# A change to a kernel

A Trainium2 kernel in raw Bass. Each change is traced through the code before it is run; then its result is given, and at the end why.

## The inputs

From the reference program:

~~~python
kernel_name = 'mk_early_fusion_embed_d2_tok_img768_r4_f64e65'
~~~

The reference program's inputs, by name, type and shape:

~~~text
x: float32 [8, 2, 128, 128]
x_txt: int32 [8, 128]
mask_BS_i2_0: int32 [8, 128]
L0_tok_proj_w: float32 [192, 512]
L0_tok_proj_b: float32 [192]
L0_tok_pos_emb: float32 [1, 64, 192]
L0_txt_token_table: float32 [8000, 192]
L0_txt_segm_table: float32 [3, 192]
L0_attn_W_biv: float32 [192, 192]
L0_attn_b_biv: float32 [192]
L0_attn_W_decay: float32 [1, 192]
L0_attn_b_decay: float32 [1]
L0_attn_W_in: float32 [192, 192]
L0_attn_b_in: float32 [192]
L0_ffn_router_w: float32 [192, 8]
L0_ffn_router_b: float32 [8]
L0_ffn_w1: float32 [8, 192, 288]
L0_ffn_b1: float32 [8, 288]
L0_ffn_w2: float32 [8, 288, 192]
L0_ffn_b2: float32 [8, 192]
L1_attn_qkv_w: float32 [576, 192]
L1_attn_proj_w: float32 [192, 192]
L1_attn_proj_b: float32 [192]
L1_ffn_ln_gamma: float32 [192]
L1_ffn_ln_beta: float32 [192]
L1_ffn_router_w: float32 [192, 8]
L1_ffn_w1: float32 [8, 192, 768]
L1_ffn_w2: float32 [8, 768, 192]
~~~

## The kernel

This version passes the check below. Parts that the changes do not touch are left out, as marked.

~~~python
from contextlib import ExitStack
import numpy as np
import concourse.bass as bass
from concourse import mybir
F32 = mybir.dt.float32
BF16 = mybir.dt.bfloat16
I32 = mybir.dt.int32
U32 = mybir.dt.uint32
ALU = mybir.AluOpType
ACT = mybir.ActivationFunctionType
AX = mybir.AxisListType.X
P = 128
B, NPATCH, NTXT, D = 8, 64, 128, 192
T = NPATCH + NTXT
NTOK = B * T
NJ = NTOK // P
NPJ = B * NPATCH // P
KC = 96
NK = D // KC
PD = 512
VOCAB, NSEG = 8000, 3
NB = D // 3
NCH = 4
NE = 8
TOPK = 2
NA = TOPK * NJ
NT = NTOK * TOPK // P + NE - 1
HID0, HID1 = 288, 768
HC0, HC1 = 96, 128
NK3 = D // 64
HALF1 = HID1 // 2
W1R = NK3 * HALF1
NH, HD = 12, 16
ROWS = NTOK + P
NPAD = 8
OROWS = NTOK + NPAD * P
EPS = 1e-5
TCH = 64
NCHUNK = T // TCH
PBLK = (8,) * 7
PAIRS = sum(PBLK)
PAIR0 = T - 2 * PAIRS
RING = 4
NWARM = 12
YRING = 8
NV = 2
C1 = 3.140625
C2 = np.pi - C1
MAGIC = 1.5 * 2.0 ** 23
C_ID, C_IOTA, C_MASK = 0, P, 2 * P
KV = KC + KC // HD
C_THR = C_MASK + KV
C_RST = C_THR + NJ
C_TOK = C_RST + NE * NJ
C_PAD = C_TOK + NA
C_PADQ = C_PAD + 1
C_EPS, C_HPI, C_PART, C_MAGIC = C_PADQ + 32, C_PADQ + 33, C_PADQ + 34, C_PADQ + 35
C_EPS2 = C_MAGIC + 2
C_TOK1 = C_EPS2 + 1
C_LAND = C_TOK1 + NA
C_PAD1 = C_LAND + 32
NCON0 = C_PAD1 + 32
C_TRI, C_ONE = NCON0, NCON0 + P
NCONST = NCON0 + 2 * P
LANDED = [16 * (sum(1 for n in range(NT) if n % YRING == (i - 1) % YRING) + (i - 1) // YRING + 1) if i else 16
          for i in range(32)]
# ... lines 67 to 72 stand in the diff
        def sb(name, shape, dt=F32):
            return ctx.enter_context(nc.sbuf_tensor(name, shape, dt))
        def sem(name):
            return ctx.enter_context(nc.semaphore(name))
        class Chain:
            def __init__(self, eng, s):
                self.eng, self.sem, self.n = eng, s, 0
            def __call__(self, ins):
                self.n += 1
                ins.then_inc(self.sem, 1)
                self.eng.wait_ge(self.sem, self.n)
        DX = D + 64
        D2 = DX + TOPK
        xd = [nc.dram_tensor(f"xn_rows{l}", [ROWS, w], F32, kind="Internal").ap() for l, w in enumerate((D, D2))]
        ybuf = nc.dram_tensor("expert_rows", [TOPK * NTOK + 32 * P, D], F32, kind="Internal").ap()
        con = sb("con", [P, NCONST])
        ident = con[:, C_ID:C_ID + P]
        iota = con[:, C_IOTA:C_IOTA + P]
        sinpos = sb("sinpos", [P, D])
        segid = sb("segid", [NSEG, 2])
        bp = sb("bp", [P, 2, D])
        h = sb("h", [P, NJ, D])
        xn = sb("xn", [P, NJ, D])
        a1 = sb("a1", [P, NJ, D])
        xT = sb("xT", [P, NK, NTOK])
        st = sb("st", [P, NJ, 6])
        mv = sb("mv", [P, NJ, 2])
        std = sb("std", [P, NJ])
        rstd = sb("rstd", [P, NJ])
        nmr = sb("nmr", [P, NJ])
        ids = sb("ids", [P, B], I32)
        ids2 = sb("ids2", [P, B], I32)
        segt = sb("segt", [NSEG, D])
        wst = sb("wst", [KC + 1, NK, 4, P])
        rw0 = sb("rw0", [KC + 1, NK, NE])
        rsum = sb("rsum", [P, 2, NE])
        corr = sb("corr", [P, NJ, NE])
        rw1 = sb("rw1", [KC + 1, NK, NE])
        rwg = sb("rwg", [KC, NK, NE])
        z = sb("z", [P, 3, NH])
        gb = sb("gb", [KC, 3, NK])
        sd2 = sb("sd2", [P, 2, NJ])
        rs2 = sb("rs2", [P, 2, NJ])
        nm2 = sb("nm2", [P, 2, NJ])
        onep = sb("onep", [P, NJ])
        lgx = sb("lgx", [P, NJ, NE])
        base = sb("base", [P, NJ, NE])
        gb2 = sb("gb2", [P, 2, NK3])
        prw = sb("prw", [KC + 1, NK, DL])
        lgs = sb("lgs", [P, NJ, NE])
        mx = sb("mx", [P, NJ, 8])
        ix = sb("ix", [P, NJ, 8], U32)
        ex = sb("ex", [P, NJ, NE + 2])
        idxf = sb("idxf", [P, NJ, 2])
        oh = sb("oh", [P, 2, NJ, NE])
        msk = sb("msk", [P, 2, NE, NJ])
# ... lines 129 to 211 left out
        xT3 = carve(reg1, NJ * D).rearrange("p (q n) -> p q n", n=3 * P)
        qkvw = carve(reg1, 3 * WQ).rearrange("p (v n) -> p v n", v=3)
# ... lines 214 to 223 left out
        kb = carve(reg2, NJ * D).rearrange("p (j n) -> p j n", j=NJ)
        vb = carve(reg2, NJ * NK * KV).rearrange("p (j n) -> p j n", n=KV)
        vb4 = vb.rearrange("p (j a) n -> p j a n", a=NK)
# ... lines 227 to 245 left out
        psum = ctx.enter_context(nc.psum_tensor("bank", [P, 8 * 512], F32))
        bank = [psum[:, 512 * i:512 * (i + 1)] for i in range(8)]
        two_banks = [psum[:, 1024 * i:1024 * (i + 1)].rearrange("p (s c) -> p s c", s=2) for i in range(4)]
# ... lines 249 to 288 left out
        kv_mm = sem("kv_mm"); k_ev = sem("k_ev"); v_ev = sem("v_ev"); q_mm = sem("q_mm"); q_ev = sem("q_ev")
# ... lines 290 to 292 left out
        res_done = sem("res_done"); l3_ev = sem("l3_ev")
# ... lines 294 to 325 left out
        def ln_cols(n, g):
            if n == 3:
                return slice(*ACC[g])
            if n == 2:
                return slice(GROUPS[2][g][0], GROUPS[2][g][-1] + 1)
            m = len(GROUPS[n][0])
            return slice(m * g, m * g + m)
# ... lines 333 to 355 left out
        def turns_of(act, link, c):
# ... lines 357 to 361 left out
            nc.scalar.activation(S.nn[:, 0], S.yy[:, 0], ACT.Copy, scale=-C1)
            nc.scalar.activation(S.nn[:, 1], S.yy[:, 0], ACT.Copy, scale=-C2).then_inc(turns_ready, 1)
# ... lines 364 to 385 left out
        def load_acc(eng, p):
# ... lines 387 to 389 left out
            for g, ab in enumerate(ACC):
                js = slice(*ab)
                eng.dma_start(buf[:, js, :], rows[:, js, :]).then_inc(acc_ld[g], 16)
        @block.sync
        def _(sp):
            sp.dma_start(projT, x["projT"].rearrange("(k p) n -> p k n", p=P)).then_inc(ld_patch, 16)
            for q in range(2):
                ts = slice(q * PD // 2, (q + 1) * PD // 2)
# ... lines 398 to 408 left out
            for k in range(NK):
                rows = slice(k * KC, (k + 1) * KC)
# ... lines 411 to 429 left out
            for g in range(3):
                js = slice(4 * g, 4 * g + 4)
                sp.wait_ge(xn_ready, NJ + 4 * g + 4)
                sp.dma_start(tok_rows(xd[0])[:, js, :], xn[:, js, :]).then_inc(xd_written, 16)
            sp.dma_start(qkvw[:, 0, :], x["qkvT"][0:P, :]).then_inc(ld_attn, 16)
            sp.dma_start(qkvw[:, 1, :], x["qkvT"][D - P:D, :]).then_inc(ld_attn, 16)
            sp.dma_start(qkvw[0:64, 2, :], x["qkvT"][P:D, :]).then_inc(ld_attn, 16)
            sp.dma_start(qkvw[64:P, 2, :], x["qkvT"][0:64, :]).then_inc(ld_attn, 16)
# ... lines 438 to 459 left out
        def _(pool):
# ... lines 461 to 500 left out
            link(G.tensor_tensor(lgx[:, NPJ:NJ, :], lgx[:, NPJ:NJ, :], std[:, NPJ:NJ].unsqueeze(2).to_broadcast(t8),
# ... lines 502 to 505 left out
            G.tensor_tensor(basew[:, :, 0, :].rearrange("p t (a e) -> p a t e", a=2),
                            base[:, NPJ:NJ, :].rearrange(two, a=2), lgx[:, NPJ:NJ, :].rearrange(two, a=2),
# ... lines 508 to 580 left out
            for i in range(NBP):
                c = slice(3 * i, 3 * i + 3)
# ... lines 583 to 593 left out
        def _(act):
# ... lines 595 to 611 left out
            def ln_norm(n, g, src):
                act.wait_ge(rstd_ready, ln_sem(n, g))
                if n == 2 and g == 0:
# ... lines 615 to 617 left out
                    link(nc.scalar.activation(nmr[:, 0:4], nmr[:, 0:4], ACT.Copy, scale=-1.0))
# ... lines 619 to 626 left out
            def keep_decay(n, ps, t0, t1):
                act.wait_ge(proj_mm, n)
                nc.scalar.activation(dec[:, :, t0:t1], ps, ACT.Tanh, scale=0.5).then_inc(ev_act, 1)
            def keep_injection(n, cc, ps, t0, t1):
                act.wait_ge(proj_mm, n)
                nc.scalar.activation(Mt[:, t0:t1, :, cc, 3].rearrange("p t a -> p a t"), ps, ACT.Copy).then_inc(ev_act, 1)
# ... lines 633 to 636 left out
            def xt_evac(q):
                act.wait_ge(xt_psum, q + 1)
                col = 256 * (q % NPAIR)
                nc.scalar.activation(xT[0:KC, :, col:col + 256],
                                     bank[q % 2][0:KC, :].rearrange("p (k t) -> p k t", k=NK),
                                     ACT.Copy).then_inc(xT_ready, 1)
# ... lines 643 to 672 left out
            nc.scalar.activation(negI, ident, ACT.Copy, scale=-1.0)
            nc.scalar.activation(halfI, ident, ACT.Copy, scale=-0.5).then_inc(neg_ready, 1)
            for cc in range(3):
                act.wait_ge(proj_mm, 8 + cc)
                nc.scalar.activation(biv[:, cc, :, NPATCH:T], text(BIV_BANK[cc]), ACT.Copy).then_inc(ev_biv, 1)
# ... lines 678 to 697 left out
            nc.scalar.activation(lgx[:, NPJ:NJ, :], bank[0][:, 0:n].rearrange("p (j e) -> p j e", e=NE), ACT.Copy)
            nc.scalar.activation(rsum[:, :, :], bank[0][:, n:n + 2 * NE].rearrange("p (v e) -> p v e", v=2),
                                 ACT.Copy).then_inc(rsum_ready, 1)
# ... lines 701 to 703 left out
            def keep_diagonal(c):
                act.wait_ge(asm_mm, 4 * (c - 1) + 1)
                nc.scalar.activation(entries(c, slice(0, 6, 5)),
                                     bank[4][:, :].rearrange("p (e a t) -> p e a t", e=2, a=NCH), ACT.Copy)
                nc.scalar.activation(entries(c, slice(10, 11)),
                                     bank[7][:, 0:U].rearrange("p (e a t) -> p e a t", e=1, a=NCH),
                                     ACT.Copy).then_inc(diag_ev, 1)
            def keep_pairs(b):
                act.wait_ge(pair_mm, b + 1)
                nc.scalar.activation(comp[b].rearrange("p i a r c -> p (i a r c)"), bank[PAIR_BANK[b]][:, 0:48 * PBLK[b]],
                                     ACT.Copy).then_inc(pair_ready, 1)
            def keep_off(c):
                for r, (bk, sl) in enumerate(((5, slice(1, 5, 3)), (6, slice(6, 10, 3)), (4, slice(2, 9, 6)))):
# ... lines 717 to 719 left out
                    nc.scalar.activation(entries(c, sl), bank[bk][:, :].rearrange("p (e a t) -> p e a t", e=2, a=NCH),
                                         ACT.Copy).then_inc(off_ev, 1)
# ... lines 722 to 724 left out
            def keep_states(g):
# ... lines 726 to 730 left out
                if g + 1 < NGRP:
                    nc.scalar.activation(hist[:, SLOTS * g + 1:end + 1].rearrange(along),
                                         ring[g % 2].rearrange(along), ACT.Copy).then_inc(hist_copied, 1)
                else:
                    act.wait_ge(odd_mult, 1)
                    nc.scalar.activation(hist[:, SLOTS * g + 2:end + 1:2].rearrange(along),
                                         ring[g % 2][:, 1:SLOTS:2].rearrange(along), ACT.Copy).then_inc(hist_copied, 1)
# ... lines 738 to 766 left out
                        last = nc.scalar.activation(oneA[:, a, :], iotab[:, :], ACT.Abs, bias=slf[:, 2, a:a + 1],
                                                    scale=-1.0)
                    link(last)
                    nc.scalar.activation(oneA[:, a0:a1_, :], oneA[:, a0:a1_, :], ACT.Relu,
                                         bias=con[:, C_ONE:C_ONE + 1], scale=-1.0).then_inc(oneS_ready, 1)
            def experts(l, func, hid):
                def nonlin(i, p):
                    act.wait_ge(g1_mm, l * NT + i + 1)
                    if hid == HID0:
                        nc.scalar.activation(hact2[:, p, 0:hid], bank[2 + p][:, 0:hid], func).then_inc(act_done, 1)
                    else:
                        half = hid // 2
                        nc.scalar.activation(hT2[:, p, 0:half], bank[2 + 2 * p][:, 0:half], func)
                        nc.scalar.activation(hT2[:, p, half:hid], bank[3 + 2 * p][:, 0:half],
                                             func).then_inc(act_done, 1)
                def copy_w1(i, p):
                    e = act.value_load(et[0:1, i:i + 1], min_val=0, max_val=NE - 1)
                    nc.scalar.activation(w1r[:, p, W1R // 2:W1R],
                                         w1b.rearrange("p e f -> p (e f)")[:, bass.ds(e * W1R + W1R // 2, W1R // 2)],
                                         ACT.Copy).then_inc(w1r_act, 1)
                    return e
                def copy_w2(i, p, e):
                    if i >= 2:
                        act.wait_ge(g2_mm, l * NT + i - 1)
                    nc.scalar.activation(w2r[:, p, :],
                                         w2b.rearrange("p e c n -> p (e c n)")[:, bass.ds(e * W2R, W2R)],
                                         ACT.Copy).then_inc(w2r_act, 1)
                nc.scalar.activation(scr[:, :], con[:, C_ONE:C_ONE + 1], func)
                act.wait_ge(route_done, l + 1)
                if l:
                    act.wait_ge(ld_ffn1, 16 * 4 * NE)
                    e0 = copy_w1(0, 0)
                    e1 = copy_w1(1, 1)
                    copy_w2(0, 0, e0)
                nonlin(0, 0)
                if l:
                    copy_w2(1, 1, e1)
                for i in range(NT):
                    if l and i + 2 < NT:
                        e = copy_w1(i + 2, i % 2)
                    if i + 1 < NT:
                        nonlin(i + 1, (i + 1) % 2)
                    if l and i + 2 < NT:
                        copy_w2(i + 2, i % 2, e)
            for ch in range(NCH):
                act.wait_ge(back_mm, 3 + ch)
                nc.scalar.activation(h[:, NPJ + ch:NPJ + ch + 5:4, :].rearrange("p a (n c) -> p a c n", c=3),
                                     bank[TB[ch]][:, 0:3 * LW].rearrange("p (c w) -> p c w", c=3)[:, :, 0:P].rearrange(
                                         "p c (a n) -> p a c n", a=2), ACT.Copy).then_inc(h_added, 1)
            ln_std(2, 1)
            ln_norm(2, 1, h)
            act.wait_ge(ex_in, 1)
            nc.scalar.activation(ex[:, :, :], ex[:, :, :], ACT.Exp).then_inc(ex_out, 1)
            route_share(0)
            experts(0, ACT.Gelu, HID0)
            load_acc(act, 1)
            def xt3_evac(q):
# ... lines 824 to 836 stand in the diff
                ln_norm(3, q, h)
                xt3_evac(q)
            for g in range(1, 3):
                ln_std(3, g + 1)
                ln_norm(3, g + 1, h)
                v_evac(g - 1)
                xt3_evac(2 * g)
                xt3_evac(2 * g + 1)
            v_evac(2)
            def att_evac(i):
                act.wait_ge(at_mm, i + 1)
                t = NPJ + 2 * i
                nc.scalar.activation(attT[0:KC, :, t * P:(t + 2) * P],
                                     bank[5][0:KC, :].rearrange("p (g t) -> p g t", g=NK), ACT.Copy).then_inc(at_ev, 1)
                nc.scalar.activation(attT[0:KC, :, i * P:(i + 1) * P],
                                     bank[6][0:KC, 0:2 * P].rearrange("p (g t) -> p g t", g=NK),
                                     ACT.Copy).then_inc(at_ev, 1)
            att_evac(0)
            att_evac(1)
            ln_std(4, 0)
            norm5(0)
            att_evac(2)
            ln_std(4, 1)
            norm5(1)
            att_evac(3)
            ln_std(4, 2)
            norm5(2)
            ln_std(4, 3)
            act.wait_ge(pr_read, 1)
            i, t = NBP - 1, NPJ + 2 * (NBP - 1)
            b0, b1 = (bank[n] for n in PR_BANK[i])
            nc.scalar.activation(h[:, i, :], b0[:, 0:D], ACT.Copy)
            link(nc.scalar.activation(h[:, t:t + 2, :], b1[:, 0:2 * DL].rearrange("p (j n) -> p j n", j=2)[:, :, 0:D],
                                      ACT.Copy))
            norm5(3)
            act.wait_ge(ex_in, 2)
            nc.scalar.activation(ex[:, :, :], ex[:, :, :], ACT.Exp).then_inc(ex_out, 1)
            route_share(1)
            experts(1, ACT.Silu, HID1)
        @block.vector
        def _(dve):
            link = Chain(dve, dve_self)
            V = nc.vector
            V.memset(xT[KC:KC + 1, 1, :], 1.0)
            V.memset(xTs[KC:KC + 1, :, 1, :], 1.0).then_inc(ones_ready, 1)
            dve.wait_ge(ld_ids, 16)
            link(V.tensor_scalar(ids2[:, :], ids[:, :], 0, VOCAB, ALU.is_lt, ALU.mult))
            link(V.tensor_tensor(ids2[:, :], ids[:, :], ids2[:, :], ALU.add))
            V.tensor_scalar(ids2[:, :], ids2[:, :], 0, VOCAB - 1, ALU.max, ALU.min).then_inc(ids_ready, 1)
            dve.wait_ge(ld_lab, 16)
            link(V.tensor_scalar(lab2, lab, 0, NSEG, ALU.is_lt, ALU.mult))
            link(V.tensor_tensor(lab3, lab, lab2, ALU.add))
            link(V.tensor_scalar(lab2, lab3, 0, NSEG - 1, ALU.max, ALU.min))
            dve.wait_ge(ld_segid, 16)
            V.tensor_scalar(ohl, lab2, segid[:, 0:1], None, ALU.is_equal).then_inc(ohl_ready, 1)
            dve.wait_ge(ld_pos, 48)
# ... lines 893 to 935 left out
            def add_tokens(q):
                dve.wait_ge(gath[q], 32)
                dve.wait_ge(seg_ev, q + 1)
                js = slice(NPJ + 2 * q, NPJ + 2 * q + 2)
# ... lines 940 to 985 left out
            V.tensor_tensor(entries(0, slice(0, 11, 5)), setB.trig, S.th[:, 0:1].to_broadcast(b3), ALU.add)
# ... lines 987 to 998 left out
            def product(t, entries, s, half):
                ch = slice(2 * half, 2 * half + 2)
# ... lines 1001 to 1005 left out
            def total(t, entries, s, half):
                ch = slice(2 * half, 2 * half + 2)
# ... lines 1008 to 1066 left out
            def route(l):
                b12, b8 = [P, NJ, NE], [P, NE, NJ]
                dve.wait_ge(zero_done, 16 * 4)
                if l == 0:
# ... lines 1071 to 1079 left out
                    norm_logits(slice(0, NPJ), bank[LG_BANK][:, 0:4 * NE].rearrange("p (j e) -> p j e", e=NE))
                    top_two(range(NPJ), False)
                    tc = slice(NPJ, NJ)
# ... lines 1083 to 1191 left out
            def experts(l, hid, hc):
                nhc = hid // hc
                def evac_x(i, p):
# ... lines 1195 to 1198 left out
                    else:
                        dst = xT64[:, p, :, :].rearrange("p k (s t) -> p k s t", s=2)
                        src = two_banks[X_BANKS[i == 1]]
# ... lines 1202 to 1220 left out
                    if i >= YRING:
                        dve.wait_ge(scat[s], 16 * turns(l, i, YRING))
                    if l == 0:
                        V.tensor_copy(ys[:, s, :], bank[6 + i % 2][:, 0:D]).then_inc(y_ev, 1)
                    else:
                        y0, y1 = (bank[b][:, 0:D] for b in Y_BANKS[i == NT - 1])
                        link(V.tensor_scalar(ys[:, s, :], y0, gs[:, i:i + 1], None, ALU.mult))
                        V.scalar_tensor_tensor(out=ys[:, s, :], in0=y1, scalar=gs[:, i:i + 1],
                                               in1=ys[:, s, :], op0=ALU.mult, op1=ALU.add).then_inc(y_ev, 1)
                if l:
                    dve.wait_ge(ld_ffn1, 16 * 4 * NE)
                for p in range(2):
                    if l:
                        copy_w(p, p)
                    evac_x(p, p)
                if l == 0:
                    evac_x(2, 0)
                    for i in range(NT):
                        if i + 3 < NT:
                            evac_x(i + 3, (i + 1) % 2)
                        evac_h(i, i % 2)
                        if i >= 1:
                            evac_y(i - 1)
                    evac_y(NT - 1)
                    return
                for i in range(NT):
                    if i + 2 < NT:
                        evac_x(i + 2, i % 2)
                        copy_w(i + 2, i % 2)
                    evac_y(i)
            route(0)
            V.memset(hTs[KC:KC + 1, :, 0:3 * P], 1.0)
            experts(0, HID0, HC0)
            V.tensor_scalar(xTs[0:KC, 0, 0, :], con[0:KC, C_ONE:C_ONE + P], gb[:, 1, 0:1], None, ALU.mult)
            V.tensor_scalar(xTs[0:KC, 0, 1, :], con[0:KC, C_ONE:C_ONE + P], gb[:, 1, 1:2], None, ALU.mult)
            for k in range(NK):
                V.tensor_scalar(xTs[0:KC, 1, k, :], con[0:KC, C_ONE:C_ONE + P], gb[:, 2, k:k + 1], None, ALU.mult)
                V.tensor_scalar(rwg[:, k, :], rw1[0:KC, k, :], gb[:, 0, k:k + 1], None, ALU.mult)
            dve.wait_ge(ld_attn, 16 * 8)
            for v in range(3):
                ins = V.tensor_scalar(qkvw[:, v, 3 * D:3 * D + NE], qkvw[:, v, 3 * D:3 * D + NE],
                                      qkvw[:, v, WQ - 1:WQ], None, ALU.mult)
            ins.then_inc(bb_ready, 1)
            V.tensor_copy(colb[:, :], con[:, C_TOK1:C_TOK1 + NA])
            dve.wait_ge(bias_mm, 1)
            V.tensor_copy(rsum[:, :, :], bank[7][:, 0:2 * NE].rearrange("p (v e) -> p v e", v=2))
            V.tensor_copy(prw[0:KC, :, D:DL], bank[7][0:KC, 3 * NE:5 * NE].rearrange("p (m e) -> p m e", m=NK))
            V.tensor_copy(prw[KC:KC + 1, 1, D:DL], bank[7][KC:KC + 1, 2 * NE:3 * NE]).then_inc(rwg_ready, 1)
            for g, ab in enumerate(ACC):
                dve.wait_ge(acc_ld[g], 16 * 2)
                for k, y in ((0, xn), (1, a1)):
                    for j in range(*ab):
                        ins = V.scalar_tensor_tensor(out=h[:, j, :], in0=y[:, j, :], scalar=gate[:, k, j:j + 1],
                                                     in1=h[:, j, :], op0=ALU.mult, op1=ALU.add)
                    link(ins)
                    if g and k == 0:
# ... lines 1277 to 1286 stand in the diff
                qv = qT[:, :, 512 * g:512 * g + 512].rearrange("p m (r a t) -> p m r a t", r=2, a=2)
                for a in range(2):
                    V.tensor_scalar(qv[:, :, :, a], bank[6 + a][0:KC, :].rearrange("p (m r t) -> p m r t", m=2, r=2),
                                    0.0, float(HD) ** -0.5, ALU.max, ALU.add).then_inc(q_ev, 1)
            def state(i):
                dve.wait_ge(st_mm, i + 1)
                if i >= 2:
                    dve.wait_ge(nd_mm, i - 1)
                for a in range(2):
                    ins = V.tensor_tensor(kvm[:, i % 2, 2 * a:2 * a + 2],
                                          bank[a][0:KC, 0:2 * KV].rearrange("p (g n) -> p g n", g=NK),
                                          con[0:KC, C_MASK:C_MASK + KV].unsqueeze(1).to_broadcast([KC, NK, KV]),
                                          ALU.mult)
                ins.then_inc(st_ev, 1)
            def ratio(i):
                dve.wait_ge(nd_mm, i + 1)
                txt = bank[2][:, 0:4 * KV].rearrange("p (a n) -> p a n", a=4)
                pat = bank[3][:, 0:2 * KV].rearrange("p (a n) -> p a n", a=2)
                hg = KC // HD
                zz = z[:, :, :].rearrange("p j (a n) -> p (j a) n", n=hg)
                V.tensor_scalar(zz[:, 2:6], txt[:, :, KC:KV], 1e-6, None, ALU.add)
                link(V.tensor_scalar(zz[:, 0:2], pat[:, :, KC:KV], 1e-6, None, ALU.add))
                link(V.reciprocal(z[:, :, :], z[:, :, :]))
                t = NPJ + 2 * i
                for lo, n, ps, dst in ((0, 2, pat, att[:, i:i + 1, :]), (2, 4, txt, att[:, t:t + 2, :])):
                    V.tensor_tensor(dst.rearrange("p j (a n e) -> p (j a) n e", n=hg, e=HD),
                                    ps[:, :, 0:KC].rearrange("p a (n e) -> p a n e", e=HD),
                                    zz[:, lo:lo + n].unsqueeze(3).to_broadcast([P, n, hg, HD]),
                                    ALU.mult).then_inc(att_ready, 1)
                dve.wait_ge(att_ready, 2 * i + 2)
            texts = "p (i v) e -> p i v e"
            def before_att():
                dve.wait_ge(l3_ev, 6)
                bt, lt, ct = (t[:, :, :].rearrange(texts, v=3)[:, :, 1:3] for t in (base, lgx, corr))
                four, eight = [P, 4, NE], [P, 4, 2, NE]
                V.tensor_tensor(base[:, 0:NJ:3, :], lgx[:, 0:NJ:3, :],
                                std[:, 0:NPJ].unsqueeze(2).to_broadcast(four), ALU.mult)
                V.tensor_tensor(corr[:, 0:NJ:3, :], rsum[:, 0:1, :].to_broadcast(four),
                                mv[:, 0:NPJ, 0:1].to_broadcast(four), ALU.mult)
                V.tensor_tensor(bt, lt, std[:, NPJ:NJ].rearrange("p (i a) -> p i a", a=2).unsqueeze(3).to_broadcast(eight),
                                ALU.mult)
                link(V.tensor_tensor(ct, rsum[:, 0:1, :].unsqueeze(1).to_broadcast(eight),
                                     mv[:, NPJ:NJ, 0:1].rearrange("p (i a) e -> p i a e", a=2).to_broadcast(eight),
                                     ALU.mult))
                link(V.tensor_tensor(base[:, :, :], base[:, :, :], corr[:, :, :], ALU.add))
                dve.sem_inc(base1_ready, 1)
            def add_att(i):
                dve.wait_ge(pr_mm, i + 1)
                t = NPJ + 2 * i
                b0, b1 = (bank[n] for n in PR_BANK[i])
                txt = b1[:, 0:2 * DL].rearrange("p (j n) -> p j n", j=2)
                V.tensor_tensor(h[:, i, :], h[:, i, :], b0[:, 0:D], ALU.add)
                V.tensor_tensor(lgs[:, 3 * i, :], b0[:, D:DL], base[:, 3 * i, :], ALU.add).then_inc(h_ready, 1)
                V.tensor_tensor(h[:, t:t + 2, :], h[:, t:t + 2, :], txt[:, :, 0:D], ALU.add)
                V.tensor_tensor(lgs[:, 3 * i + 1:3 * i + 3, :], txt[:, :, D:DL], base[:, 3 * i + 1:3 * i + 3, :],
                                ALU.add).then_inc(h_ready, 1)
                dve.wait_ge(h_ready, 2 + 2 * i + 2)
                ln_start(4, i, h)
            def shift(i0, i1):
                c = slice(3 * i0, 3 * i1)
# ... lines 1347 to 1352 left out
            def scale(i0, i1):
                c = slice(3 * i0, 3 * i1)
# ... lines 1355 to 1357 left out
            def last_rows():
# ... lines 1359 to 1361 left out
                txt = b1[:, 0:2 * DL].rearrange("p (j n) -> p j n", j=2)
# ... lines 1363 to 1369 left out
                V.tensor_tensor(lgs[:, 3 * i, :], b0[:, D:DL], corr[:, 3 * i, :], ALU.subtract)
                link(V.tensor_tensor(lgs[:, 3 * i + 1:3 * i + 3, :], txt[:, :, D:DL], corr[:, 3 * i + 1:3 * i + 3, :],
# ... lines 1372 to 1408 left out
        def _(pe):
            MM = nc.tensor.matmul
            def keep_busy(n, bk):
                for _ in range(n):
                    MM(bank[bk][:, :], con[:, 0:P // 2].bitcast(BF16), con[:, 0:2 * P].bitcast(BF16), start=True, stop=True)
# ... lines 1414 to 1435 left out
                    ins.then_inc(seg_mm, 1)
            pe.wait_ge(ld_con, 16)
            keep_busy(4, 3)
            def tokens(q):
                pe.wait_ge(gath[q], 32)
                MM(bank[4 + q][:, 0:2 * D], ident, xn[:, NPJ + 2 * q:NPJ + 2 * q + 2, :].rearrange("p j n -> p (j n)"),
                   start=False, stop=True).then_inc(tok_mm, 1)
            def t_pair(n, q):
                m = XT_BASE[n]
                src, cols = xn, (2 * q, 2 * q + 1)
                if n == 2:
                    src = h
                    pe.wait_ge(h_added, 1)
                else:
                    pe.wait_ge(xn_ready, (n - 1) * NJ + 2 * q + 2)
                if m + q >= 2:
                    pe.wait_ge(xT_ready, m + q - 1)
                if n == 3:
                    two = xn[:, 2 * q:2 * q + 2, :].rearrange("p j n -> p (j n)")
                    for v in range(3):
                        ins = nc.tensor.transpose(bank[q % 2][:, v * P:(v + 1) * P], two[:, v * P:(v + 1) * P], ident)
                    ins.then_inc(xt_psum, 1)
                    return
                for k in range(NK):
                    for jj in range(2):
                        ins = nc.tensor.transpose(bank[q % 2][0:KC, (2 * k + jj) * P:(2 * k + jj + 1) * P],
                                                  src[:, cols[jj], k * KC:(k + 1) * KC], ident)
                ins.then_inc(xt_psum, 1)
            def logits():
                pe.wait_ge(pair_ready, len(PBLK))
                pe.wait_ge(xT_ready, XT_BASE[2] + 2)
                for j in range(NPJ):
                    for k in range(NK):
                        ins = MM(bank[LG_BANK][:, j * NE:(j + 1) * NE], xT[0:KC, k, j * P:(j + 1) * P],
                                 rw0[0:KC, k, :], start=(k == 0), stop=(k == NK - 1))
                ins.then_inc(lg_mm, 1)
            def ranks(l):
                keep_busy((24, 28)[l], 2)
                pe.wait_ge(msk_ready, l + 1)
                tile_c, upto_c = (msk[:, w].rearrange("p e j -> p (e j)") for w in range(2))
                MM(bank[7][:, 96:192], con[:, C_TRI:C_TRI + P], tile_c, start=True, stop=False)
                MM(bank[7][:, 96:192], con[:, C_ONE:C_ONE + P], upto_c, start=False, stop=True)
                MM(bank[7][:, 192:192 + NE], con[:, C_ONE:C_ONE + P], msk[:, 1, :, NJ - 1],
                   start=True, stop=True).then_inc(rank_mm, 1)
                half = NAACT // 2
                order = [*range(NAACT, NAP[l]), *range(half), *range(NAP[l], NA), *range(half, NAACT)]
                keep_busy((16, 14)[l], 2)
                pe.wait_ge(oneB_ready, l + 1)
                for n, a in enumerate(order):
                    if a < NAACT:
                        pe.wait_ge(oneS_ready, 2 * l + a // half + 1)
                    elif a < NAP[l]:
                        pe.wait_ge(oneP_ready, l * (NAP[0] - NAACT) + a - NAACT + 1)
                    else:
                        pe.wait_ge(one_ready, l * (NA - NAP[0]) + a - NAP[l] + 1)
                    ins = MM(bank[6][:, 0:NV * 32], oneA[:, a, :],
# ... lines 1492 to 1498 stand in the diff
                    w1v = w1.rearrange("p e k f -> p (e k f)")
                    w2v = w2.rearrange("p e c n -> p (e c n)")
                def expert_of(i):
                    return pe.value_load(et[0:1, i:i + 1], min_val=0, max_val=NE - 1)
                def t_x(i):
                    s = i % RING
                    pe.wait_ge(xs_ready[s], 16 * (turns(l, i, RING) + 1))
                    if l == 0:
                        for k in range(NK):
                            ins = nc.tensor.transpose(bank[s % 2][0:KC, k * P:(k + 1) * P],
                                                      xs[:, s, k * KC:(k + 1) * KC], ident)
                    else:
                        if i >= 2:
                            pe.wait_ge(tx_ev, NT + (i if i > 2 else 1))
                        dst = two_banks[X_BANKS[i == 1]]
                        for k in range(NK3):
                            for a in range(2):
                                rs = slice(64 * a, 64 * a + 64)
                                ins = nc.tensor.transpose(
                                    dst[:, a, 64 * k:64 * k + 64],
                                    xs[rs, s, 64 * k:64 * k + P],
                                    con[rs, C_ID + 64 * a:C_ID + 64 * a + 64])
                    ins.then_inc(tx_mm, 1)
                def g1(i, p, e):
                    pe.wait_ge(tx_ev, l * NT + i + 1)
                    if l == 0:
                        for k in range(NK):
                            r = rows(k, biased)
                            ins = MM(bank[2 + p][:, 0:hid], xTs[0:r, p, k, :],
                                     w1v[0:r, bass.ds(e * (NK * hid) + k * hid, hid)],
                                     start=(k == 0), stop=(k == NK - 1))
                        ins.then_inc(g1_mm, 1)
                        return
                    pe.wait_ge(w1r_act, i + 1)
                    pe.wait_ge(w1r_dve, i + 1)
                    for c in range(nhc // 2):
                        for k in range(NK3):
                            for a in range(2):
                                rs = slice(64 * a, 64 * a + 64)
                                col = k * HALF1 + c * hc
                                ins = MM(bank[2 + 2 * p + a][:, c * P:(c + 1) * P], w1r[rs, p, col:col + hc],
                                         xT64[rs, p, k, :], start=(c == 0 and k == 0),
                                         stop=(c == nhc // 2 - 1 and k == NK3 - 1))
                    ins.then_inc(g1_mm, 1)
                def t_h(i, p):
                    pe.wait_ge(act_done, l * NT + i + 1)
                    for c in range(nhc):
                        ins = nc.tensor.transpose(bank[4 + p][0:hc, c * P:(c + 1) * P], hact2[:, p, c * hc:(c + 1) * hc], ident)
                    ins.then_inc(th_mm, 1)
                def g2(i, p, e):
                    if l == 0:
                        pe.wait_ge(th_ev, i + 1)
                    else:
                        pe.wait_ge(act_done, NT + i + 1)
                        pe.wait_ge(w2r_act, i + 1)
                    if l:
# ... lines 1555 to 1558 left out
                    for c in range(nhc):
# ... lines 1560 to 1565 left out
                        for a in range(2):
                            rs = slice(64 * a, 64 * a + 64)
                            ins = MM(bank[Y_BANKS[i == NT - 1][a]][:, 0:D], hT2[rs, p, c * P:(c + 1) * P],
                                     w2r[rs, p, c * D:(c + 1) * D],
# ... lines 1570 to 1602 left out
            def project(ps, cc, w, first, n):
                for k in range(NK):
                    r = rows(k)
                    for hf in range(2):
                        ins = MM(ps[64 * hf:64 * hf + 64, :], wst[0:r, k, cc, w:w + 64],
# ... lines 1608 to 1612 left out
            keep_busy(1, 3)
            t_pair(1, 1)
            keep_busy(3, 3)
# ... lines 1616 to 1629 left out
            keep_busy(12, 6)
            t_pair(1, 4)
            t_pair(1, 5)
            keep_busy(7, 6)
# ... lines 1634 to 1656 left out
            keep_busy(24, 1)
# ... lines 1658 to 1702 left out
                        for a in range(2):
                            ins = MM(bank[q][NPATCH * a:NPATCH * (a + 1), c * P:(c + 1) * P],
                                     hist[:, 1:NPATCH + 1, 2 * q + a, c], ident, start=True, stop=True)
                    ins.then_inc(back_mm, 1)
            assemble(1)
            assemble(2)
            pe.wait_ge(pair_ready, 1)
            patches_back()
            pair_sums(1)
            t_pair(2, 0)
            t_pair(2, 1)
            for b in range(2, len(PBLK)):
                pair_sums(b)
            pe.wait_ge(xT_ready, XT_BASE[2] + 2)
            pe.wait_ge(pair_ready, 5)
            pe.wait_ge(base_ready, 1)
            def by_component(ch):
                return bank[TB[ch]][:, 0:3 * LW].rearrange("p (c w) -> p c w", c=3)
            for ch in range(NCH):
                for f in range(2):
                    MM(by_component(ch)[:, :, 64 * f:64 * f + 64], ident,
                       h[:, NPJ + ch + 4 * f, :].rearrange("p (n c) -> p c n", c=3), start=(f == 0), stop=False)
                MM(by_component(ch)[:, :, P:LW], ident, basew[:, ch], start=False, stop=False)
            pe.wait_ge(pair_ready, 7)
            keep_busy(5, 7)
            logits()
            keep_busy(5, 7)
            pe.wait_ge(ld_idw, 16)
            pe.wait_ge(odd_ready, 2)
            pe.wait_ge(hist_copied, NGRP)
            for ch in range(NCH):
                for c in range(3):
                    ins = MM(by_component(ch)[:, c, :], hist[:, NPATCH + 1:T + 1, ch, c], idw[:, c, :],
                             start=False, stop=(c == 2))
                ins.then_inc(back_mm, 1)
            ranks(0)
            experts(0, HID0, HC0, w1a, w2a, True)
            pe.wait_ge(bb_ready, 1)
            pe.wait_ge(ld_attn, 16 * 8)
            for v in range(3):
                for k in range(NK):
                    lhs = (con[0:KC, C_ONE:C_ONE + P], xTs[0:KC, 0, k, :], xTs[0:KC, 1, k, :])[v]
                    MM(bank[7][:, v * NE:(v + 1) * NE], lhs, (rw1 if v == 1 else rwg)[0:KC, k, :],
                       start=(k == 0), stop=(k == NK - 1))
            for m in range(NK):
                for k in range(NK):
                    ins = MM(bank[7][0:KC, (3 + m) * NE:(4 + m) * NE], prn[:, k, m * KC:(m + 1) * KC], rwg[:, k, :],
                             start=(k == 0), stop=(k == NK - 1))
            ins.then_inc(bias_mm, 1)
            keep_busy(18, 6)
            t_pair(3, 0)
            def kv_mms(g):
                if g:
                    pe.wait_ge(k_ev, 2 * g)
                    pe.wait_ge(v_ev, 2 * g)
                def whole(r):
# ... lines 1759 to 1783 stand in the diff
                else:
                    pe.wait_ge(rwg_ready, 1)
                def half(m):
                    return slice(m * 2 * P, (m + 1) * 2 * P)
                for m in range(2):
                    for a in range(2):
                        MM(bank[6 + a][0:KC, half(m)], qkvw[:, a, m * KC:(m + 1) * KC],
                           xT3[:, 2 * g:2 * g + 2, 2 * a * P:(2 * a + 1) * P], start=(m == 0), stop=False)
                for m in range(2):
                    for a in range(2):
                        rs = slice(64 * a, 64 * a + 64)
                        ins = MM(bank[6 + a][0:KC, half(m)], qkvw[rs, 2, m * KC:(m + 1) * KC],
                                 xT3[rs, 2 * g:2 * g + 2, P:2 * P], start=False, stop=(m == 1))
                ins.then_inc(q_mm, 1)
            def sums(i):
                pe.wait_ge(att_ones, 1)
                pe.wait_ge(k_ev, 2 * (1 + i // 2) + 2)
                pe.wait_ge(v_ev, 2 * (1 + i // 2) + 2)
                if i == 0:
                    pe.wait_ge(xT_ready, XT_BASE[3] + NPAIR)
                else:
                    pe.wait_ge(st_ev, i)
                for a in range(2):
                    b = NPJ + 2 * i + a
                    for g in range(NK):
                        MM(bank[a][0:KC, g * KV:(g + 1) * KV], kb[:, b, g * KC:(g + 1) * KC], vb[:, 2 * b + g, :],
                           start=(g == 0), stop=False)
                for g in range(NK):
                    for a in range(2):
                        ph = slice(NPATCH * a, NPATCH * a + NPATCH)
                        ins = MM(bank[a][0:KC, g * KV:(g + 1) * KV], kb[ph, i, g * KC:(g + 1) * KC],
                                 vb[ph, 2 * i + g, :], start=False, stop=(g == NK - 1))
                ins.then_inc(st_mm, 1)
            def numden(i):
                pe.wait_ge(st_ev, i + 1)
                pe.wait_ge(q_ev, 2 * (1 + i // 2) + 2)
                if i == 0:
                    pe.wait_ge(k_ev, 6)
                    pe.wait_ge(v_ev, 6)
                else:
                    pe.wait_ge(att_ready, 2 * i)
                for a in range(2):
                    for g in range(NK):
                        q0 = P * i + NPATCH * a
                        MM(bank[3][NPATCH * a:NPATCH * (a + 1), g * KV:(g + 1) * KV], qT[:, g, q0:q0 + NPATCH],
                           kvm[:, i % 2, 2 * a + g, :], start=True, stop=True)
                for a in range(2):
                    for g in range(NK):
                        q0 = P * (NPJ + 2 * i + a)
                        ins = MM(bank[2][:, (2 * a + g) * KV:(2 * a + g + 1) * KV], qT[:, g, q0:q0 + P],
                                 kvm[:, i % 2, 2 * a + g, :], start=True, stop=True)
                ins.then_inc(nd_mm, 1)
            def t_trio(src, i, b0, b1):
                for k in range(NK):
                    for a in range(2):
                        nc.tensor.transpose(b0[0:KC, (2 * k + a) * P:(2 * k + a + 1) * P],
# ... lines 1840 to 1849 left out
            def out_proj(i):
# ... lines 1851 to 1854 left out
                for bk, j in zip((b0[:, 0:DL], b1[:, 0:DL], b1[:, DL:2 * DL]), trio(i)):
# ... lines 1856 to 1860 left out
            def rows_ahead(i):
# ... lines 1862 to 1864 left out
                for n, (bk, j) in enumerate(zip((b0[:, 0:DL], b1[:, 0:DL], b1[:, DL:2 * DL]), trio(i))):
                    MM(bk[:, 0:D], ident, h[:, j, :], start=(n < 2), stop=False)
                    MM(bk[:, D:DL], ident, base[:, 3 * i + n, :], start=False, stop=False)
# ... lines 1868 to 1981 left out
~~~

## The check

Each version is built for the chip and then run in the instruction-level simulator with its race detector on. The run must end, and the outputs must be finite and agree with the reference within bounds. A version can fail by a data race, a semaphore race, a deadlock, NaN or inf, wrong values, a read of memory that it has not written, or a refusal by the build. The simulator fills memory that was never written with NaN and refuses most reads of bytes that still belong to an earlier tile.

## Change 1, to the kernel above

~~~diff
--- before.py
+++ after.py
@@ -67,6 +67,7 @@
 LAND = (min(LANDED[1:]) - 16, max(LANDED))
 WQ = 3 * D + NE + 1
 DL = D + NE
+WKV = D + DL
 def build(nc, x, out):
     ctx = ExitStack()
     with ctx:
@@ -824,13 +825,13 @@
                 act.wait_ge(xt_psum, XT_BASE[3] + q + 1)
                 nc.scalar.activation(xT3[:, q, :], bank[q % 2][:, 0:3 * P], ACT.Copy).then_inc(xT_ready, 1)
             def v_evac(g):
-                act.wait_ge(kv_mm, 2 * g + 2)
-                for a in range(2):
-                    ps = bank[4 + a][:, 0:2 * DL].rearrange("p (j n) -> p j n", j=2)
-                    c = slice(3 * a, 3 * a + 7, 6) if g == 0 else slice(6 * g - 5 + a, 6 * g - 1 + a, 3)
-                    nc.scalar.activation(lgx[:, c, :], ps[:, :, D:DL], ACT.Copy).then_inc(l3_ev, 1)
-                    nc.scalar.activation(vb4[:, 4 * g + a:4 * g + 4:2, :, 0:KC],
-                                         ps[:, :, 0:D].rearrange("p j (a n) -> p j a n", a=NK),
+                for r in range(2):
+                    act.wait_ge(k_ev, 2 * g + r + 1)
+                    ps, q = two_banks[1 + r], 2 * g + r
+                    c = slice(6 * r, 6 * r + 4, 3) if g == 0 else slice(3 * q - 5, 3 * q - 3)
+                    nc.scalar.activation(lgx[:, c, :], ps[:, :, 2 * D:WKV], ACT.Copy).then_inc(l3_ev, 1)
+                    nc.scalar.activation(vb4[:, 2 * q:2 * q + 2, :, 0:KC],
+                                         ps[:, :, D:2 * D].rearrange("p j (a n) -> p j a n", a=NK),
                                          ACT.Copy).then_inc(v_ev, 1)
             for q in range(2):
                 ln_std(3, q)
@@ -1277,10 +1278,10 @@
                         ln_end(3, g - 1)
                 ln_start(3, g, h)
             def k_evac(g):
-                dve.wait_ge(kv_mm, 2 * g + 1)
-                for a in range(2):
-                    V.tensor_scalar(kb[:, 4 * g + a:4 * g + 4:2, :],
-                                    bank[2 + a][:, 0:2 * D].rearrange("p (j n) -> p j n", j=2),
+                for r in range(2):
+                    dve.wait_ge(kv_mm, 2 * g + r + 1)
+                    q = 2 * g + r
+                    V.tensor_scalar(kb[:, 2 * q:2 * q + 2, :], two_banks[1 + r][:, :, 0:D],
                                     0.0, float(HD) ** -0.5, ALU.max, ALU.add).then_inc(k_ev, 1)
             def q_evac(g):
                 dve.wait_ge(q_mm, g + 1)
@@ -1492,7 +1493,7 @@
                              oneB[:, a, 0:NV, :].rearrange("p v q -> p (v q)"),
                              start=(n == 0), stop=(n == NA - 1))
                 ins.then_inc(inv_mm, 1)
-                keep_busy(16, 7)
+                keep_busy((24, 16)[l], 7)
             def experts(l, hid, hc, w1, w2, biased):
                 nhc = hid // hc
                 if l == 0:
@@ -1759,25 +1760,20 @@
                     q = 2 * g + r
                     pe.wait_ge(xT_ready, XT_BASE[3] + q + 1)
                     for a in range(2):
-                        for w in range(2):
-                            n = (D, DL)[w]
-                            MM(bank[2 + 2 * w + a][:, r * n:(r + 1) * n], xT3[:, q, 2 * a * P:(2 * a + 1) * P],
-                               qkvw[:, a, (1 + w) * D:(1 + w) * D + n], start=(r == 0), stop=False)
-                def halves(r, w):
+                        MM(bank[2 + 2 * r + a][:, 0:WKV], xT3[:, q, 2 * a * P:(2 * a + 1) * P],
+                           qkvw[:, a, D:D + WKV], start=True, stop=False)
+                def halves(r):
                     for a in range(2):
                         rs = slice(64 * a, 64 * a + 64)
-                        n = (D, DL)[w]
-                        ins = MM(bank[2 + 2 * w + a][:, r * n:(r + 1) * n], xT3[rs, 2 * g + r, P:2 * P],
-                                 qkvw[rs, 2, (1 + w) * D:(1 + w) * D + n], start=False, stop=(r == 1))
-                    return ins
+                        ins = MM(bank[2 + 2 * r + a][:, 0:WKV], xT3[rs, 2 * g + r, P:2 * P],
+                                 qkvw[rs, 2, D:D + WKV], start=False, stop=True)
+                    ins.then_inc(kv_mm, 1)
                 whole(0)
                 if g == 0:
                     t_pair(3, 1)
-                for w in range(2):
-                    halves(0, w)
+                halves(0)
                 whole(1)
-                for w in range(2):
-                    halves(1, w).then_inc(kv_mm, 1)
+                halves(1)
             def q_mms(g):
                 if g:
                     pe.wait_ge(q_ev, 2 * g)
~~~

### Trace

1. The hunks in order.
 - Constants: `WKV = D + DL` = 192 + 200 = 392.
 - ACT `v_evac(g)`: the wait moves from `kv_mm` to `k_ev`. The source becomes `two_banks[1 + r]`, with K at 0:192, V at 192:384 and logits at 384:392. The destinations are `lgx` and `vb4`; the semaphores raised are `l3_ev` and `v_ev`.
 - DVE `k_evac(g)`: one `kv_mm` wait per r, source `two_banks[1 + r]`, destination `kb`.
 - `ranks`: the trailing `keep_busy` on bank 7 goes from 16 to 24 matmuls for l = 0.
 - PE `kv_mms`: banks become `2 + 2 * r + a`, each 392 columns wide. `kv_mm` rises after each `halves`.

2. Operand sizes. `WQ` = 585, and `qkvw[:, a, D:D + WKV]` is columns 192:584, inside 585. Previously w = 0 read 192:384 and w = 1 read 384:584, which is the same set joined. The output is 392 fp32 = 1568 bytes, under one 2 KiB bank. Column 584 is the per-row factor that `V.tensor_scalar` uses, and it is not read here. No new memory is allocated.

3. Does each bank hold the intended token tile? For g = 0, r = 0 the banks are 2 (a = 0) and 3 (a = 1), with q = 0. For r = 1 they are 4 and 5, with q = 1. `two_banks[1]` is `psum[:, 1024:2048]`, banks 2 and 3; `two_banks[2]` is banks 4 and 5. The s axis is therefore a, and token slot j = 2q + a. Old `kb[:, 4 * g + a:4 * g + 4:2, :]` put r at 4g + a + 2r, the same j. At g = 1, r = 1, q = 3 the new slice is 6:8. At g = 2, r = 1, q = 5 it is 10:12. All agree.

4. V and logits. `vb4[:, 2 * q:2 * q + 2, :, 0:KC]` is [128, 2, 2, 96], and `ps[:, :, D:2 * D]` splits to the same shape.
 - `lgx`, g = 0: the old slice gave 3a + 6r. The new `slice(6 * r, 6 * r + 4, 3)` gives 0, 3 for r = 0 and 6, 9 for r = 1, so it matches.
 - `lgx`, g = 1: the old one gave 1 + a + 3r. The new `slice(3 * q - 5, 3 * q - 3)` gives 1, 2 at q = 2 and 4, 5 at q = 3.
 - `lgx`, g = 2: it gives 7, 8 and 10, 11. Every slot is covered once, with two elements each.

5. Could the accumulation flags lose a partial sum? `whole(0)` writes bank 2 then bank 3 with `start=True`, and `halves(0)` adds with `start=False, stop=True` over the same 392 columns. `whole(1)` starts banks 4 and 5 only, so its clear cannot reach banks 2 and 3: the Trainium skill's PSUM page limits a clear to the bank written. `t_pair(3, 1)` between them writes bank 1. The old form kept two r groups in one bank under one start; the new form has one group per bank, so nothing is shared.

6. Row tiles. In `halves`, a = 0 uses rows 0:64 into bank 2 + 2r, and a = 1 uses rows 64:128 into bank 3 + 2r. Both operands start on the same partition, 0 or 64. The two row tiles never write one bank, so the PSUM page's collision between row tiles does not arise. `then_inc` sits on the a = 1 matmul; matmuls complete in program order per the TensorE page, so a = 0 is done too.

7. Do DVE and ACT now meet on a bank? Both read banks 2 and 3 in r = 0, a real hazard since K and V share a bank. DVE: `dve.wait_ge(kv_mm, 2 * g + r + 1)`, read, `.then_inc(k_ev, 1)`. ACT: `act.wait_ge(k_ev, 2 * g + r + 1)`, then read. For g = 0: k_ev = 1 follows DVE's read of banks 2, 3, and ACT reads them while DVE may read 4, 5. ACT touches 4, 5 only at k_ev = 2. For g = 2 the values are 5 and 6. The k_ev wait also carries the PE write, since DVE waited on `kv_mm` before its read. That pair is ordered.

8. PE overwriting banks. `kv_mms(g)` waits `k_ev` ≥ 2g and `v_ev` ≥ 2g. At g = 1 both of group 0's K reads and V reads are finished. The logits reads precede the V copies on ACT, and the ScalarE queue is strict FIFO. Within a group, PE writes 4, 5 while DVE and ACT read 2, 3: different banks. At g = 2 the values are 4 and 4. At `numden(0)`, `k_ev` 6 and `v_ev` 6 guard banks 2 and 3. The next use of banks 4 and 5 after that is in lines left out or is `att_evac`'s bank 5, whose transposes follow `att_ready`.

9. Counts elsewhere. `k_ev`, `v_ev` and `l3_ev` still rise by 2 per group, 6 in all. `sums(0)` waits 4 and 4, covering kb slots 0 to 7; it reads 4, 5 and 0. `sums(2)` waits 6. `before_att` waits `l3_ev` 6. `kv_mm` also reaches 6, but value 2g + 1 now means r = 0 finished, and both printed users were rewritten for that.

10. Is there a cycle? New edge: ACT `v_evac(g)` needs DVE `k_evac(g)`. On ACT, `v_evac(0)` stands after `ln_norm(3, 2, h)` and before `xt3_evac(2)` and `ln_std(3, 3)`. DVE's printed loop over `ACC` ends with `ln_end(3, g - 1)` for g = 3, that is group 2, and `ln_start(3, 3)`. `ln_end(3, 2)` needs only ACT's `ln_std(3, 2)`, ahead of `v_evac(0)`. `k_evac(0)` needs PE's `kv_mms(0)`, which needs `xT_ready` from `xt3_evac(0)` and `(1)`, again ahead.

11. The remaining risk of a cycle: if DVE calls `ln_end(3, 3)` before `k_evac(0)`, it waits on an ACT step behind `v_evac(0)`, which waits on `k_evac(0)`. Likewise `before_att()` ahead of `k_evac(2)` would never see `l3_ev` 6. The call order is in lines left out, so this stays open.

12. For group 2: PE `sums(0)` needs `xT_ready` + 6 from `xt3_evac(5)`, ahead of `v_evac(2)`. A `state(0)` placed before `k_evac(2)` is therefore harmless. `numden(0)` already needed `k_ev` 6, so `ratio(0)` must follow `k_evac(2)` in the passing code. No cycle from those.

13. `keep_busy((24, 16)[l], 7)`: l = 0 gets 24, l = 1 keeps 16. These are `start=True, stop=True` writes to bank 7, issued at the same place with the same earlier waits and no semaphore. The count changes time only; a reader of bank 7 ordered before 16 of them is ordered before 24.

14. Operand legality. DVE `tensor_scalar` takes one PSUM input of [128, 2, 192] spanning two banks and writes SBUF; ACT likewise. Neither writes PSUM. Element starts are fp32 aligned.

15. Weighing. Indices, flags, bank ownership and counts all close. The riskiest new access is ACT's read of the bank DVE also reads, closed by `act.wait_ge(k_ev, 2 * g + r + 1)`. What stays open is the unseen DVE call order, which could only give a deadlock. The forecast is a pass.

Verdict before the run: it passes the check (chance of passing: 87 in 100).

### Result

The version passed the check. It also gave the right result on a Trainium2 chip.

## Why change 1 passed

A near version failed with a data race:

~~~text
PsumBankConflict: PSUM bank conflict (core 0): DVE READ(bank) and the earlier Activation READ(bank) both use PSUM bank 2, partitions 0-31, and nothing orders them: the earlier instruction is Activation instruction #186 and engine DVE is only synchronized with Activation instructions through #180.
Prior Instruction I-1591 : ACT Activation out=[dt.float32@reg2_set+5376:[[9216, 128], [102, 4], [1, 96]]] in=[dt.float32@bank_set+1216:[[4096, 128], [512, 2], [1, 192]], 0, 1, 0] func=ActivationFunctionType.Copy  update:S[v_ev]++1
[cut]
~~~

From that version to this one:

~~~diff
--- before.py
+++ after.py
@@ -827,5 +827,5 @@
             def v_evac(g):
                 for r in range(2):
-                    act.wait_ge(kv_mm, 2 * g + r + 1)
+                    act.wait_ge(k_ev, 2 * g + r + 1)
                     ps, q = two_banks[1 + r], 2 * g + r
                     c = slice(6 * r, 6 * r + 4, 3) if g == 0 else slice(3 * q - 5, 3 * q - 3)
~~~

The riskiest spot is the pair of banks that K and V now share. Before the change, `k_evac` read `bank[2 + a]` and `v_evac` read `bank[4 + a]`, so both could start from `kv_mm` freely. Now both read `two_banks[1 + r]`: banks 2 and 3 for r = 0, banks 4 and 5 for r = 1.

The columns differ, but that does not help. The Trainium skill's PSUM page says that two engines on one bank and quadrant collide, reads against reads included.

`act.wait_ge(k_ev, 2 * g + r + 1)` keeps it right. `k_ev` rises on the DVE read of that pair, so the ACT reads start after it. DVE had itself waited for `kv_mm`, so the matmuls are covered as well.

The near version differs in that line alone: ACT waited for `kv_mm`, the same value DVE waits for. Its message names a DVE read and an Activation read on bank 2 that nothing orders. The Activation source starts at element 1216 = 1024 + 192, the V columns of bank 2, and it raises `v_ev`. The DVE read is likely the K read in `k_evac`, since the printed part does not show that instruction.

Reuse by the next group is held by the PE waits `pe.wait_ge(k_ev, 2 * g)` and `pe.wait_ge(v_ev, 2 * g)`.

The trace in hindsight. The forecast was right. Step 7 decided it: it saw that K and V share a bank and closed the read pair with the `k_ev` wait, the exact line the near version lacks. Step 8 closed reuse by the next group.

No printed line contradicts the recounted slices, banks and semaphore values. One clause in step 8, "whose transposes follow `att_ready`", rests on left-out lines, and step 10's claim of what `ln_end(3, 2)` needs rests on a body that is left out. Steps 11 and 15 left the DVE call order open; the completed run settles that this order makes no deadlock with the new wait of ACT on `k_ev`. The right result on a chip agrees with it.

To carry over. When a change packs results that two engines evacuate into one PSUM bank, check that one engine's read waits for the other's read, not only for the matmul, even where both only read and the columns differ. Then check that the wait adds no cycle.
